# Causal attention with layer norms, then a quantised gated feed-forward block

A Trainium2 kernel in Tile, and a series of changes to it. Each change is traced through the code, then its result is given.

The attention part walks steps (batch, block of four heads, group of 512 queries). In each period PE forms one chunk of scores, ACT exponentiates it into `pT`, and one period later PE multiplies it by the values into `po`. PE also sums the denominators in `pd`, for `g > 0` at the step's last chunk and partly through an accumulating DMA into a `sum` tile. Row maxima run `LEAD = 12` periods ahead, and projections, transposes, masked terms and output rows are queued in `lanes` and `whole` and emitted by `fill` and `fill_whole`. In the attention part all five engines stand in `manual_schedule`, so each takes its instructions in the written order, while Tile adds the waits and releases a slot after the last access to its tile. The feed-forward part then runs gate, up and down products from `x2`, with split `F32R` operands if the weights pass `fits`, otherwise in `F32`.

## The inputs

The reference program's inputs, by name, type and shape:

~~~text
L0_attn_x: float32 [4, 1024, 512]
L0_attn_Wqkv: float32 [512, 1536]
L0_attn_bqkv: float32 [1536]
L0_attn_Wo: float32 [512, 512]
L0_attn_bo: float32 [512]
L0_ffn_gate_w: int32 [2048, 512]
L0_ffn_gate_scale: float32 [2048]
L0_ffn_up_w: int32 [2048, 512]
L0_ffn_up_scale: float32 [2048]
L0_ffn_down_w: int32 [512, 2048]
L0_ffn_down_scale: float32 [512]
~~~

## The kernel

This version passes the check below.

~~~python
import math
from contextlib import ExitStack
import concourse.bass as bass
import concourse.tile as tile
from concourse import mybir
from concourse.bass import ts
from concourse.masks import make_identity
from concourse._compat import with_exitstack
F32 = mybir.dt.float32
F32R = mybir.dt.float32r
BF16 = mybir.dt.bfloat16
I32 = mybir.dt.int32
AF = mybir.ActivationFunctionType
ALU = mybir.AluOpType
AX = mybir.AxisListType
P = 128
MASKED = -10000.0
ZERO_POINT = 128.0
EPS = 1e-5
EXACT = 4096.0 - ZERO_POINT
@with_exitstack
def tile_attn_ffn_sandwich(
    ctx: ExitStack,
    tc: tile.TileContext,
    x: bass.AP,
    wqkv: bass.AP,
    bqkv: bass.AP,
    wo: bass.AP,
    bo: bass.AP,
    gate_wt: bass.AP,
    gate_s: bass.AP,
    up_wt: bass.AP,
    up_s: bass.AP,
    down_wt: bass.AP,
    down_s: bass.AP,
    out: bass.AP,
):
    nc = tc.nc
    B, S, H = x.shape
    I = gate_wt.shape[1]
    HC = H // P
    D = 32
    HPB = P // D
    NJ = S // P
    NT = B * NJ
    IC = I // P
    GT = 4
    RSQ = 1.0 / math.sqrt(D)
    IB = 256
    pre = {}
    keep = ctx.enter_context(tc.tile_pool(name="keep", bufs=1))
    dram = ctx.enter_context(
        tc.tile_pool(name="between", bufs=1, space=bass.MemoryType.DRAM)
    )
    x2 = dram.tile([B, S, H], F32, tag="x2", name="x2")
    ident = keep.tile([P, P], F32, tag="ident", name="ident")
    make_identity(nc, ident)
    minus_half = keep.tile([P, 1], F32, tag="minus_half", name="minus_half")
    nc.gpsimd.memset(minus_half, -0.5)
    def mean_rstd(pool, tiles, name):
        n = len(tiles)
        mv = pool.tile([P, n, 2], F32, tag="mv", name=f"mv_{name}")
        for i, t in enumerate(tiles):
            st = pool.tile([P, 6], F32, tag="st", name=f"st_{name}_{i}")
            nc.vector.bn_stats(st, t)
            nc.vector.bn_aggr(mv[:, i, :], st)
        rs = pool.tile([P, n], F32, tag="rs", name=f"rs_{name}")
        nc.gpsimd.tensor_scalar_add(rs, mv[:, :, 1], EPS)
        nc.gpsimd.tensor_tensor(
            mv[:, :, 1], rs, minus_half.to_broadcast((P, n)), ALU.pow
        )
        return mv
    def normalized(dst, src, mv, i):
        nc.vector.tensor_scalar(
            dst, src, mv[:, i, 0:1], mv[:, i, 1:2], ALU.subtract, ALU.mult
        )
    with ExitStack() as actx:
        pctx = actx.enter_context(ExitStack())
        wproj = pctx.enter_context(tc.tile_pool(name="a_proj", bufs=1))
        pxn = pctx.enter_context(tc.tile_pool(name="a_xn", bufs=2))
        def right(name, bufs):
            return actx.enter_context(tc.tile_pool(name=name, bufs=bufs, side="right"))
        e1, e2, e3, p4 = right("a_e1", 1), right("a_e2", 2), right("a_e3", 3), right("a_4", 4)
        cpool = right("a_w", 1)
        p1, p2, p3 = right("a_1", 1), right("a_2", 2), right("a_3", 3)
        ppt = right("a_pt", 6)
        ps_st = actx.enter_context(
            tc.tile_pool(name="a_st", bufs=1, space=bass.MemoryType.PSUM)
        )
        ps_big = actx.enter_context(
            tc.tile_pool(name="a_big", bufs=2, space=bass.MemoryType.PSUM)
        )
        ps_acc = actx.enter_context(
            tc.tile_pool(name="a_acc", bufs=1, space=bass.MemoryType.PSUM)
        )
        wsrc = wqkv.rearrange("(c p) n -> p c n", p=P)
        w_in = {}
        def load_w(hb, parts):
            for which in parts:
                t = wproj.tile([P, HC, P], F32, tag=f"w{which}{hb}", name=f"w{which}{hb}")
                o = which * H + hb * P
                nc.scalar.dma_start(t, wsrc[:, :, o : o + P])
                w_in[which, hb] = t
        wo_sb = cpool.tile([P, HC, H], F32, tag="wo", name="wo_sb")
        b_sb = cpool.tile([P, 3 * HC], F32, tag="b_in", name="b_sb")
        bo_sb = e1.tile([P, H], F32, tag="bo", name="bo_sb")
        nc.scalar.dma_start(b_sb, bqkv)
        load_w(0, range(2))
        rest = [lambda: load_w(0, [2])]
        for hb in range(1, HC):
            rest += [lambda hb=hb, k=k: load_w(hb, [k]) for k in range(3)]
        rest += [
            lambda: nc.scalar.dma_start(wo_sb, wo.rearrange("(c p) n -> p c n", p=P)),
            lambda: nc.scalar.dma_start(bo_sb, bo.to_broadcast((P, H))),
        ]
        bq_sb = cpool.tile([P, HC], F32, tag="bq", name="bq_sb")
        nc.vector.tensor_scalar_mul(bq_sb, b_sb[:, :HC], RSQ)
        ident_bf = cpool.tile([P, P], BF16, tag="ident_bf", name="ident_bf")
        nc.vector.tensor_copy(ident_bf, ident)
        bound = cpool.tile([P, P], F32, tag="bound", name="bound")
        nc.gpsimd.memset(bound, 3.0e38)
        nc.gpsimd.affine_select(
            out=bound, in_=bound, compare_op=ALU.is_ge, fill=MASKED, base=0,
            pattern=[[-1, P]], channel_multiplier=1,
        )
        zero = cpool.tile([P, 1], F32, tag="zero", name="zero")
        nc.gpsimd.memset(zero, 0.0)
        masked = cpool.tile([P, 1], F32, tag="masked", name="masked")
        nc.gpsimd.memset(masked, MASKED)
        ones = cpool.tile([P, D], F32, tag="ones", name="ones")
        nc.gpsimd.memset(ones, 1.0)
        ones_bf = cpool.tile([P, P], BF16, tag="ones_bf", name="ones_bf")
        nc.gpsimd.memset(ones_bf, 1.0)
        sel = cpool.tile([P, P], BF16, tag="sel", name="sel")
        nc.gpsimd.memset(sel, 0.0)
        for h in range(HPB):
            nc.gpsimd.memset(sel[h * D : h * D + 3, h * D : (h + 1) * D], 1.0)
        behind = e1.tile([P, S], F32, tag="behind", name="behind")
        nc.gpsimd.iota(
            behind, pattern=[[-1, S]], base=S - 1, channel_multiplier=0,
            allow_small_or_imprecise_dtypes=True,
        )
        least = [
            cpool.tile([P, 4, HPB], F32, tag=f"least{g}", name=f"least{g}")
            for g in range(S // 512)
        ]
        for g, t in enumerate(least):
            nc.gpsimd.memset(t, -MASKED)
        nc.gpsimd.affine_select(
            out=least[-1], in_=least[-1], compare_op=ALU.is_gt, fill=3.0e38,
            base=4 * P - 1, pattern=[[-P, 4], [0, HPB]], channel_multiplier=-1,
        )
        wide = [
            cpool.tile([P, 4, HPB, D], BF16, tag=f"wide{k}", name=f"wide{k}")
            for k in range(2)
        ]
        for t in wide:
            nc.gpsimd.memset(t, 0.0)
        blocks = [
            src[r * P : (r + 1) * P, k * 512 : (k + 1) * 512]
            for src in (gate_wt, up_wt, down_wt)
            for r in range(src.shape[0] // P)
            for k in range(src.shape[1] // 512)
        ]
        fits = keep.tile([1, 1], I32, tag="fits", name="fits")
        greatest = keep.tile([P, len(blocks)], F32, tag="greatest", name="greatest")
        actx.enter_context(
            tc.manual_schedule(
                engines={
                    mybir.EngineType.PE, mybir.EngineType.Activation,
                    mybir.EngineType.DVE, mybir.EngineType.Pool, mybir.EngineType.SP,
                }
            )
        )
        G = S // 512
        steps = [(b, hb, g) for b in range(B) for hb in range(HC) for g in range(G)]
        at = {}
        n_periods = 0
        for step in steps:
            at[step] = n_periods
            n_periods += 4 * (step[2] + 1)
        LEAD = 12
        state = {}
        later = []
        def by_columns(out, pairs):
            for c, (lhsT, rhs) in enumerate(pairs):
                for k in range(P // D):
                    nc.tensor.matmul(
                        out[k * D : (k + 1) * D, :],
                        lhsT=lhsT[:, k * D : (k + 1) * D],
                        rhs=rhs,
                        start=(c == 0),
                        stop=(c == len(pairs) - 1),
                    )
        def maxima(step, jj, k, halves, alone=False):
            b, hb, g = step
            if ("nm", step) not in state:
                state["nm", step] = e3.tile(
                    [P, 2, 4, HPB], F32, tag="nm", name=f"nm_{b}_{hb}_{g}"
                )
            nm = state["nm", step]
            qT, kT = state["q", b, hb], state["k", b, hb]
            j = 4 * g + jj
            n = min((j + 1) * P - 512 * k, 512)
            for u in halves:
                pool, tag = (ps_st, "st") if alone and u else (ps_big, "big")
                sc = pool.tile(
                    [P, 2, 512], F32, tag=tag,
                    name=f"sc_{b}_{hb}_{j}_{k}_{u}",
                )
                for h in (2 * u, 2 * u + 1):
                    nc.tensor.matmul(
                        sc[:, h % 2, :n],
                        lhsT=qT[h * D : (h + 1) * D, ts(j, P)],
                        rhs=kT[h * D : (h + 1) * D, 512 * k : 512 * k + n],
                        start=True,
                        stop=True,
                    )
                if k == g:
                    nc.vector.tensor_tensor(
                        sc[:, :, n - P : n], sc[:, :, n - P : n],
                        bound.unsqueeze(1).to_broadcast((P, 2, P)), ALU.min,
                    )
                nc.vector.tensor_reduce(
                    nm[:, k, jj, 2 * u : 2 * u + 2], sc[:, :, :n], AX.X, ALU.max, negate=True
                )
        def shift_parts(step):
            g = step[2]
            nm = state["nm", step]
            m = nm[:, 0]
            if g:
                nc.vector.tensor_tensor(m, m, nm[:, 1], ALU.min)
            nc.vector.tensor_tensor(m, m, least[g], ALU.min)
            w = wide[g % 2]
            nc.vector.tensor_copy(w[:, :, :, 0], m)
            nc.vector.tensor_tensor(m, m, w[:, :, :, 0], ALU.subtract)
            nc.vector.tensor_copy(w[:, :, :, 1], m)
            nc.vector.tensor_tensor(w[:, :, :, 2], m, w[:, :, :, 1], ALU.subtract)
        def shift_rows(step):
            b, hb, g = step
            w = wide[g % 2]
            pm = ps_big.tile([P, 4, P], BF16, tag="big", name=f"pm_{b}_{hb}_{g}")
            for jj in range(4):
                nc.tensor.transpose(
                    pm[:, jj, :], w[:, jj].rearrange("p h d -> p (h d)"), ident_bf
                )
            mT = p2.tile([P, 512], BF16, tag="mT", name=f"mT_{b}_{hb}_{g}")
            nc.scalar.copy(mT, pm.rearrange("p j n -> p (j n)"))
            state["mT", step] = mT
        def masked_part(step):
            b, hb, g = step
            mT, vl = state["mT", step], state["vl", b, hb]
            pb = ps_big.tile([P, 512], F32, tag="big", name=f"pb_{b}_{hb}_{g}")
            nc.tensor.matmul(pb, lhsT=sel, rhs=mT, start=True, stop=True)
            t1 = e1.tile([P, 512], F32, tag="t1", name=f"t1_{b}_{hb}_{g}")
            nc.scalar.activation(t1, pb, AF.Exp, bias=masked)
            t2 = e1.tile([P, 512], F32, tag="t2", name=f"t2_{b}_{hb}_{g}")
            def counts():
                if g == G - 1:
                    nc.gpsimd.memset(t1[:, 511:512], 0.0)
                nc.gpsimd.tensor_tensor(t2, behind[:, ts(g, 512)], t1, ALU.mult)
            def sums():
                nc.gpsimd.tensor_tensor(t1, t1, vl[:, 512 * g + 1 : 512 * g + 513], ALU.mult)
            later.extend((counts, sums))
            state["extra", step] = t1, t2
        def weights(step, c, halves):
            b, hb, g = step
            qT, kT, mT = state["q", b, hb], state["k", b, hb], state["mT", step]
            q0 = max(c * P, 512 * g)
            n = 512 * (g + 1) - q0
            st = {}
            for u in halves:
                pool, tag = (ps_big, "big") if u and len(halves) > 1 else (ps_st, "st")
                st[u] = pool.tile([P, 2, 512], F32, tag=tag, name=f"st_{b}_{hb}_{g}_{c}_{u}")
            heads = [h for u in halves for h in (2 * u, 2 * u + 1)]
            for h in heads:
                nc.tensor.matmul(
                    st[h // 2][:, h % 2, :n],
                    lhsT=ones_bf[h * D : h * D + 3, :],
                    rhs=mT[h * D : h * D + 3, 512 - n :],
                    start=True,
                    stop=False,
                )
            for h in heads:
                nc.tensor.matmul(
                    st[h // 2][:, h % 2, :n],
                    lhsT=kT[h * D : (h + 1) * D, ts(c, P)],
                    rhs=qT[h * D : (h + 1) * D, q0 : q0 + n],
                    start=False,
                    stop=True,
                )
            for u in halves:
                to_sum = g > 0 and c == 0
                pT = (p2 if to_sum else ppt).tile(
                    [P, 2, 512], F32, tag="sum" if to_sum else "pT",
                    name=f"pT_{b}_{hb}_{g}_{c}_{u}",
                )
                if to_sum:
                    state["sum", step, u] = pT
                nc.scalar.activation(pT[:, :, :n], st[u][:, :, :n], AF.Exp)
                if c >= 4 * g:
                    nc.gpsimd.affine_select(
                        out=pT[:, :, :P], in_=pT[:, :, :P], compare_op=ALU.is_ge, fill=0.0,
                        base=0, pattern=[[0, 2], [1, P]], channel_multiplier=-1,
                    )
                state["pT", step, c, u] = pT
        def values(step, c):
            b, hb, g = step
            v = state["vt", b, hb]
            n = 512 * (g + 1) - max(c * P, 512 * g)
            first, last = c == 0, c == 4 * g + 3
            if first:
                for t in ("po", "pd"):
                    state[t] = ps_acc.tile([P, 512], F32, tag=t, name=f"{t}_{b}_{hb}_{g}")
            def product(t, pT, n, start, stop):
                for h in range(HPB):
                    nc.tensor.matmul(
                        state[t][h * D : (h + 1) * D, 512 - n :],
                        lhsT=v[:, c, h * D : (h + 1) * D] if t == "po" else ones,
                        rhs=pT[h // 2][:, h % 2, :n],
                        start=start,
                        stop=stop,
                    )
            pT = [state["pT", step, c, u] for u in range(2)]
            product("po", pT, n, first, last)
            if g == 0:
                product("pd", pT, n, first, last)
            elif c > 4 * g:
                waiting = state.setdefault(("pd", step), [])
                waiting.append((pT, n))
                if last:
                    total = [state.pop(("sum", step, u)) for u in range(2)]
                    waiting.insert(0, (total, 512))
                    for k, (t, n) in enumerate(waiting):
                        product("pd", t, n, k == 0, k == len(waiting) - 1)
        def add_up(step, c, u):
            if 0 < c <= 4 * step[2]:
                nc.gpsimd.dma_start(
                    state["sum", step, u], state["pT", step, c, u], accum_op=ALU.add
                )
        def finish(step):
            b, hb, g = step
            if g == 0:
                state["o", b, hb] = (p2 if hb < HC - 1 else p1).tile(
                    [P, S], F32, tag=f"o{hb}", name=f"o_{b}_{hb}"
                )
            o = state["o", b, hb]
            t1, t2 = state.pop(("extra", step))
            nc.vector.tensor_tensor(t2, state["pd"], t2, ALU.add)
            nc.vector.tensor_tensor(t1, state["po"], t1, ALU.add)
            def divide(k):
                nc.vector.reciprocal(t2[:, ts(k, P)], t2[:, ts(k, P)])
                nc.gpsimd.tensor_tensor(
                    o[:, ts(4 * g + k, P)], t1[:, ts(k, P)], t2[:, ts(k, P)], ALU.mult
                )
            for k in range(4):
                later.append(lambda k=k: divide(k))
        def ln_load(b, j):
            xr = e3.tile([P, H], F32, tag="xr", name=f"xr_{b}_{j}")
            nc.sync.dma_start(xr, x[b, j * P : (j + 1) * P, :])
            state["xr", b, j] = xr
        def ln_stats(b, j):
            state["mv", b, j] = mean_rstd(p4, [state["xr", b, j]], f"a{b}_{j}")
        def ln_norm(b, j):
            xn = e2.tile([P, H], F32, tag="xn", name=f"xn_{b}_{j}")
            normalized(xn, state.pop(("xr", b, j)), state.pop(("mv", b, j)), 0)
            state["xn", b, j] = xn
        def ln_turn(b, j):
            if j == 0:
                state["xnT", b] = pxn.tile([P, HC, S], F32, tag="xnT", name=f"xnT_{b}")
            xn = state.pop(("xn", b, j))
            pt = ps_big.tile([P, HC, P], F32, tag="big", name=f"xt_{b}_{j}")
            for c in range(HC):
                nc.tensor.transpose(pt[:, c, :], xn[:, ts(c, P)], ident)
            nc.scalar.copy(state["xnT", b][:, :, ts(j, P)], pt)
        def project(b, hb, which, q):
            xnT = state["xnT", b]
            name = "qkv"[which], b, hb
            if name not in state:
                state[name] = (p3 if which < 2 else p1).tile(
                    [P, S], F32, tag=f"in{which}", name=f"in_{b}_{hb}_{which}"
                )
            pq = ps_big.tile([P, 256], F32, tag="big", name=f"pq_{b}_{hb}_{which}_{q}")
            by_columns(pq, [(w_in[which, hb][:, c, :], xnT[:, c, ts(q, 256)]) for c in range(HC)])
            t = state[name][:, ts(q, 256)]
            if which == 0:
                nc.scalar.activation(t, pq, AF.Identity, bias=bq_sb[:, hb : hb + 1], scale=RSQ)
            else:
                bias = b_sb[:, which * HC + hb : which * HC + hb + 1]
                nc.scalar.activation(t, pq, AF.Identity, bias=bias)
        def turn_v(b, hb, half):
            if half == 0:
                state["vt", b, hb] = p2.tile([P, NJ, P], F32, tag="vt", name=f"vt_{b}_{hb}")
            vT = state["v", b, hb]
            pv = ps_big.tile([P, 4, P], F32, tag="big", name=f"pv_{b}_{hb}_{half}")
            for i in range(4):
                nc.tensor.transpose(pv[:, i, :], vT[:, ts(4 * half + i, P)], ident)
            nc.vector.tensor_copy(state["vt", b, hb][:, 4 * half : 4 * half + 4, :], pv)
        def later_v(b, hb):
            vl = e2.tile([P, S + 1], F32, tag="vl", name=f"vl_{b}_{hb}")
            state["vl", b, hb] = vl
            nc.gpsimd.memset(vl[:, S : S + 1], 0.0)
            nc.vector.tensor_tensor_scan(
                vl[:, S - 1 :: -1], state.pop(("v", b, hb))[:, ::-1],
                zero.to_broadcast((P, S)), 0.0, ALU.add, ALU.add,
            )
        def project_out(b, j, half):
            if half == 0:
                xo = e2.tile([P, H], F32, tag="xo", name=f"xo_{b}_{j}")
                nc.sync.dma_start(xo, x[b, j * P : (j + 1) * P, :])
                state["y"] = e2.tile([P, H], F32, tag="y", name=f"y_{b}_{j}"), xo
            y, xo = state["y"]
            py = ps_big.tile([P, 256], F32, tag="big", name=f"py_{b}_{j}_{half}")
            by_columns(
                py, [(state["o", b, c][:, ts(j, P)], wo_sb[:, c, ts(half, 256)]) for c in range(HC)]
            )
            nc.vector.tensor_tensor(y[:, ts(half, 256)], py, bo_sb[:, ts(half, 256)], ALU.add)
            if half == 1:
                state["ymv", b, j] = mean_rstd(p4, [y], f"o{b}_{j}"), y, xo
        def store_out(b, j):
            mv, y, xo = state.pop(("ymv", b, j))
            normalized(y, y, mv, 0)
            nc.gpsimd.tensor_tensor(xo, xo, y, ALU.add)
            nc.sync.dma_start(x2[b, j * P : (j + 1) * P, :], xo)
        def look_load(n):
            if n < len(blocks):
                state["look", n] = e2.tile([P, 512], I32, tag="look", name=f"look_{n}")
                nc.sync.dma_start(state["look", n], blocks[n])
        def look(n):
            nc.vector.tensor_reduce(
                greatest[:, n : n + 1], state.pop(("look", n)), AX.X, ALU.max,
                apply_absolute_value=True,
            )
            look_load(n + 1)
        def ffn_begin():
            pctx.close()
            pool = ctx.enter_context(tc.tile_pool(name="pre", bufs=1))
            tiles = {
                "gs": [P, IC], "us": [P, IC], "ds": [P, H], "rows": [P, GT, H],
                "hi": [P, HC, GT * P], "lo": [P, HC, GT * P],
                "g": [P, HC, IB], "u": [P, HC, IB], "d": [P, IB // P, H],
            }
            for k, shape in tiles.items():
                dtype = F32 if k in ("gs", "us", "ds", "rows") else F32R
                pre[k] = pool.tile(shape, dtype, tag=f"pre_{k}", name=f"pre_{k}")
            raw = actx.enter_context(tc.tile_pool(name="a_raw", bufs=1))
            for i in range(GT):
                nc.sync.dma_start(pre["rows"][:, i, :], x2[0, i * P : (i + 1) * P, :])
            for k, src in (
                ("g", gate_wt.rearrange("(c p) i -> p c i", p=P)[:, :, :IB]),
                ("u", up_wt.rearrange("(c p) i -> p c i", p=P)[:, :, :IB]),
                ("d", down_wt.rearrange("(k p) h -> p k h", p=P)[:, : IB // P, :]),
            ):
                state["raw", k] = raw.tile(tiles[k], I32, tag=f"raw_{k}", name=f"raw_{k}")
                nc.sync.dma_start(state["raw", k], src)
            nc.sync.dma_start(pre["gs"], gate_s)
            nc.sync.dma_start(pre["us"], up_s)
            nc.sync.dma_start(pre["ds"], down_s.to_broadcast((P, H)))
        def ffn_stage(i):
            if i < GT:
                row = pre["rows"][:, i, :]
                xn = e2.tile([P, H], F32, tag="xn", name=f"xn2_{i}")
                normalized(xn, row, mean_rstd(p4, [row], f"f{i}"), 0)
                state["xn2", i] = xn
            if i > 0:
                xn = state.pop(("xn2", i - 1))
                pt = ps_big.tile([P, HC, P], F32, tag="big", name=f"xt2_{i - 1}")
                for c in range(HC):
                    nc.tensor.transpose(pt[:, c, :], xn[:, ts(c, P)], ident)
                hi, lo = (pre[k][:, :, ts(i - 1, P)] for k in ("hi", "lo"))
                nc.scalar.copy(hi, pt)
                nc.vector.tensor_tensor(lo, pt, hi, ALU.subtract)
            if i < 3:
                k = "gud"[i]
                nc.vector.tensor_scalar_add(pre[k], state.pop(("raw", k)), -ZERO_POINT)
        def check_weights():
            pf = ps_big.tile([P, P], F32, tag="big", name="pf")
            most = p4.tile([P, 1], F32, tag="most", name="most")
            nc.vector.tensor_reduce(most, greatest, AX.X, ALU.max)
            nc.tensor.transpose(pf[:1, :], most, ident)
            top = p4.tile([1, 1], F32, tag="top", name="top")
            nc.vector.tensor_reduce(top, pf[:1, :], AX.X, ALU.max)
            nc.vector.tensor_scalar(fits, top, EXACT, None, ALU.is_le)
        FULL = 1.75
        lanes = {k: [] for k in ("qk", "v", "out")}
        whole = {k: [] for k in ("rows", "ln", "turn")}
        emitted = {}
        def put(lane, cost, due, ready, f, *args):
            lane.append((cost, due, ready, f, args))
        def count(what):
            emitted[what] = emitted.get(what, 0) + 1
        def in_piece(b, hb, which, q):
            project(b, hb, which, q)
            count(("v" if which == 2 else "qk", b, hb))
        def ln_stage(b, j):
            if j < NJ:
                ln_load(b, j)
            if 0 <= j - 1 < NJ:
                ln_stats(b, j - 1)
            if 0 <= j - 2 < NJ:
                ln_norm(b, j - 2)
            if 0 <= j - 3 < NJ:
                ln_turn(b, j - 3)
            count(("ln", b))
        def turn_piece(b, hb, half):
            turn_v(b, hb, half)
            if half:
                later_v(b, hb)
        def out_piece(b, j, half):
            if half == 0 and ("ymv", b, j - 1) in state:
                store_out(b, j - 1)
            project_out(b, j, half)
        NQ = S // 256
        for b in range(B):
            here, after = at[b, 0, 0], at[b, 0, 0] + n_periods // B
            for j in range(NJ + 3):
                put(whole["ln"], 0, here - 24, lambda p, t=here - 46: p >= t, ln_stage, b, j)
            for hb in range(HC):
                i = at[b, hb, 0]
                for q in range(NQ):
                    for which in range(2):
                        put(lanes["qk"], FULL, i - LEAD - 1,
                            lambda p, b=b, i=i: p >= i - 24 and emitted.get(("ln", b)) == NJ + 3,
                            in_piece, b, hb, which, q)
                early = 2 if (b, hb) == (B - 1, HC - 1) else 0
                for q in range(NQ):
                    put(lanes["v"], FULL, i - 4 - 2 * early,
                        lambda p, b=b, i=i - early:
                            p >= i - 11 and emitted.get(("ln", b)) == NJ + 3,
                        in_piece, b, hb, 2, q)
                for half in range(2):
                    put(whole["turn"], 0, i - 2,
                        lambda p, b=b, hb=hb, n=NQ // 2 * (half + 1):
                            emitted.get(("v", b, hb), 0) >= n,
                        turn_piece, b, hb, half)
            for j in range(NJ):
                for half in range(2):
                    due = after + (36 if b == B - 2 else 15)
                    put(lanes["out"], FULL, min(due, n_periods - 1 if j < 4 else n_periods + 9),
                        lambda p, t=after - 5 if j < 4 else after + 3: p >= t,
                        out_piece, b, j, half)
            put(lanes["out"], 0.1, due, lambda p: True, store_out, b, NJ - 1)
        def heads(of, p):
            return sorted(
                (lane[0][1], k) for k, lane in of.items() if lane and lane[0][2](p)
            )
        def piece(lane):
            cost, due, ready, f, args = lane.pop(0)
            f(*args)
            return cost
        spare = [0.0]
        def rate(p):
            may = sorted(w[:2][::-1] for lane in lanes.values() for w in lane if w[2](p))
            got = total = 0.0
            for due, cost in may:
                total += cost
                got = max(got, total / max(due + 1 - p, 1))
            return got
        def fill(p, most):
            while most > 0:
                ahead = heads(lanes, p)
                if not ahead:
                    spare[0] = min(spare[0], FULL)
                    return
                due, k = ahead[0]
                if spare[0] < lanes[k][0][0] / 2 and due > p:
                    return
                spare[0] -= piece(lanes[k])
                most -= 1
        def fill_whole(p):
            ahead = heads(whole, p)
            if ahead:
                piece(whole[ahead[0][1]])
            return bool(ahead)
        while emitted.get(("ln", 0)) != NJ + 3:
            piece(whole["ln"])
            if emitted["ln", 0] >= NJ:
                rest.pop(0)()
            turned = emitted["ln", 0] - 3
            if turned > 0 and turned % 2 == 0:
                for _ in range(2):
                    piece(lanes["qk"])
        assert emitted["qk", 0, 0] == 2 * NQ
        units = []
        for step in steps:
            g = step[2]
            units += [(step, jj, 0) for jj in range(4) if g]
            units += [(step, jj, g) for jj in (3, 2, 1, 0)]
        tiles = [(step, c) for step in steps for c in range(4 * (step[2] + 1))]
        looks = iter(range(len(blocks)))
        look_load(0)
        for p in range(-LEAD, n_periods + 1):
            unit = units[p + LEAD] if p + LEAD < len(units) else None
            now = tiles[p] if 0 <= p < n_periods else None
            before = tiles[p - 1] if p >= 1 else None
            spare[0] = max(spare[0], -FULL / 2) + rate(p)
            if rest:
                rest.pop(0)()
            for u in range(2):
                if now and (unit or u == 0):
                    weights(*now, [u] if unit else range(2))
                if unit and now:
                    maxima(*unit, [1 - u])
                elif unit and u == 0:
                    maxima(*unit, range(2), alone=True)
                if later:
                    later.pop(0)()
                if before:
                    add_up(*before, u)
                if u == 0:
                    if before:
                        values(*before)
                        if before[1] == 4 * before[0][2] + 3:
                            finish(before[0])
                    if not fill_whole(p) and (not now or now[1] - 4 * now[0][2] > 1):
                        fill(p, 1)
            if unit and unit[1:] == (0, unit[0][2]):
                shift_parts(unit[0])
                put(whole["rows"], 0, p, lambda q, p=p: q > p, shift_rows, unit[0])
            if now and now[1] == 1:
                put(whole["rows"], 0, p + 1, lambda q, p=p: q > p, masked_part, now[0])
            fill(p, 9)
            if p >= 0 and p % 4 != 3:
                n = next(looks, None)
                if n is not None:
                    look(n)
            if p > at[B - 1, HC - 1, 0] - LEAD and not pre and not (lanes["qk"] or lanes["v"]):
                ffn_begin()
                for i in range(GT + 1):
                    put(whole["ln"], 0, n_periods, lambda q, t=p + 3 + i: q >= t, ffn_stage, i)
                put(whole["ln"], 0, n_periods, lambda q: True, check_weights)
        for k in ("rows", "ln", "turn"):
            assert not whole[k], (k, len(whole[k]))
        while later:
            later.pop(0)()
        assert next(looks, None) is None and pre
        while lanes["out"]:
            piece(lanes["out"])
        assert not any(lanes.values()), lanes
    def ffn(exact):
        MM = F32R if exact else F32
        with ExitStack() as fctx:
            fctx.enter_context(
                tc.manual_schedule(
                    engines={
                        mybir.EngineType.PE, mybir.EngineType.Activation,
                        mybir.EngineType.DVE, mybir.EngineType.Pool,
                    }
                )
            )
            def pool(name, bufs, **kw):
                return fctx.enter_context(
                    tc.tile_pool(name=name, bufs=bufs, reuse_waits="tile", **kw)
                )
            wpool = pool("f_w", 1)
            p1 = pool("f_1", 1)
            p3 = pool("f_3", 3)
            p2 = pool("f_2", 2)
            p4 = pool("f_4", 4)
            spool = pool("f_stage", 3)
            e1 = pool("f_e", 1)
            ps_acc = pool("f_acc", 1, space=bass.MemoryType.PSUM)
            ps_gu = pool("f_gu", 4, space=bass.MemoryType.PSUM)
            gs_sb, us_sb, ds_sb = pre["gs"], pre["us"], pre["ds"]
            gw, uw, dw = [], [], []
            gsrc = gate_wt.rearrange("(c p) i -> p c i", p=P)
            usrc = up_wt.rearrange("(c p) i -> p c i", p=P)
            dsrc = down_wt.rearrange("(k p) h -> p k h", p=P)
            def load_blocks(k):
                for blocks, what, src, shape in (
                    (gw, "g", gsrc[:, :, ts(k, IB)], [P, HC, IB]),
                    (uw, "u", usrc[:, :, ts(k, IB)], [P, HC, IB]),
                    (dw, "d", dsrc[:, ts(k, IB // P), :], [P, IB // P, H]),
                ):
                    raw = spool.tile(shape, I32, tag="raw", name=f"raw_{what}{k}")
                    nc.sync.dma_start(raw, src)
                    w = wpool.tile(shape, MM, tag=f"{what}{k}", name=f"{what}{k}")
                    nc.vector.tensor_scalar_add(w, raw, -ZERO_POINT)
                    blocks.append(w)
            rows, means, xns, normed = {}, {}, {}, {}
            def load_rows(t0):
                b, j = divmod(t0, NJ)
                t = p2.tile([P, GT, H], F32, tag="x2", name=f"x2_{t0}")
                rows[t0] = [t[:, i, :] for i in range(GT)]
                for i, row in enumerate(rows[t0]):
                    nc.sync.dma_start(row, x2[b, (j + i) * P : (j + i + 1) * P, :])
            def layernorm_means(t0, tiles):
                mv = mean_rstd(p4, [rows[t0][i] for i in tiles], f"f{t0 + tiles[0]}")
                for k, i in enumerate(tiles):
                    means[t0 + i] = mv, k
            def layernorm_tile(t0, i):
                if i == 0:
                    if exact and t0 // GT % 2 == 0:
                        normed[t0] = [pre["hi"], pre["lo"]]
                    else:
                        normed[t0] = [
                            (p1 if exact else p2).tile(
                                [P, HC, GT * P], MM, tag=f"xnT2{k}", name=f"xnT2{k}_{t0}"
                            )
                            for k in range(1 + exact)
                        ]
                xn = p2.tile([P, H], F32, tag="xn2", name=f"xn2_{t0 + i}")
                normalized(xn, rows[t0][i], *means[t0 + i])
                xns[t0 + i] = xn
            def layernorm_turn(t0, i):
                xn = xns.pop(t0 + i)
                pt = ps_gu.tile([P, HC, P], F32, tag="gu", name=f"xt2_{t0 + i}")
                for c in range(HC):
                    nc.tensor.transpose(pt[:, c, :], xn[:, ts(c, P)], ident)
                parts = [t[:, :, ts(i, P)] for t in normed[t0]]
                nc.scalar.copy(parts[0], pt)
                if exact:
                    nc.vector.tensor_tensor(parts[1], pt, parts[0], ALU.subtract)
            def gate_up(t0, i):
                pg = ps_gu.tile([P, 512], F32, tag="gu", name=f"pg_{t0}_{i}")
                pu = ps_gu.tile([P, 512], F32, tag="gu", name=f"pu_{t0}_{i}")
                xnT = normed[t0]
                for dst, w in ((pg, gw), (pu, uw)):
                    for c in range(HC):
                        for k, part in enumerate(xnT):
                            nc.tensor.matmul(
                                dst,
                                lhsT=w[i * P // IB][:, c, ts(i % (IB // P), P)],
                                rhs=part[:, c, :],
                                start=(c == 0 and k == 0),
                                stop=(c == HC - 1 and k == len(xnT) - 1),
                            )
                s = p2.tile([P, 512], F32, tag="s", name=f"s_{t0}_{i}")
                nc.scalar.activation(s, pg, AF.Silu, scale=gs_sb[:, i : i + 1])
                h = (p2 if exact else p3).tile([P, 512], F32, tag="h", name=f"h_{t0}_{i}")
                nc.vector.scalar_tensor_tensor(
                    h, pu, us_sb[:, i : i + 1], s, ALU.mult, ALU.mult
                )
                if not exact:
                    return [h]
                parts = [
                    p3.tile([P, 512], F32R, tag=f"h{k}", name=f"h{k}_{t0}_{i}")
                    for k in range(2)
                ]
                nc.scalar.copy(parts[0], h)
                nc.vector.tensor_tensor(parts[1], h, parts[0], ALU.subtract)
                return parts
            acc = {}
            def down(t0, i, h, tiles=range(GT)):
                if i == 0:
                    acc[t0] = [
                        ps_acc.tile([P, H], F32, tag=f"acc{t}", name=f"acc_{t0}_{t}")
                        for t in range(GT)
                    ]
                for t in tiles:
                    for k, part in enumerate(h):
                        nc.tensor.matmul(
                            acc[t0][t],
                            lhsT=part[:, ts(t, P)],
                            rhs=dw[i * P // IB][:, i % (IB // P), :],
                            start=(i == 0 and k == 0),
                            stop=(i == IC - 1 and k == len(h) - 1),
                        )
            def empty(t0, i):
                if i == 0:
                    out_y[t0] = e1.tile([P, GT, H], F32, tag="y2", name=f"y2_{t0}"), {}
                nc.vector.tensor_tensor(out_y[t0][0][:, i, :], acc[t0][i], ds_sb, ALU.mult)
            def measure(t0, i):
                y, mv = out_y[t0]
                mv[i] = mean_rstd(p4, [y[:, i, :]], f"y{t0 + i}")
            def store(t0, i, last=False):
                y, mv = out_y[t0]
                b, j = divmod(t0 + i, NJ)
                normalized(y[:, i, :], y[:, i, :], mv[i], 0)
                add = nc.vector if last else nc.gpsimd
                add.tensor_tensor(y[:, i, :], y[:, i, :], rows[t0][i], ALU.add)
                nc.sync.dma_start(out[b, j * P : (j + 1) * P, :], y[:, i, :])
            out_y = {}
            if exact:
                for blocks, k in (gw, "g"), (uw, "u"), (dw, "d"):
                    blocks.append(pre[k])
                rows[0] = [pre["rows"][:, i, :] for i in range(GT)]
                normed[0] = [pre["hi"], pre["lo"]]
            else:
                load_rows(0)
                layernorm_means(0, range(GT))
                for i in range(GT):
                    layernorm_tile(0, i)
                    layernorm_turn(0, i)
                load_blocks(0)
            kept = []
            for t0 in range(0, NT, GT):
                for i in range(IC):
                    kept.append((t0, i, gate_up(t0, i)))
                    if t0 == 0 and i % 2 == 0 and i < IC - 2:
                        load_blocks(i // 2 + 1)
                    was, nxt = t0 - GT, t0 + GT
                    if was >= 0 and 1 <= i <= 2:
                        for t in (2 * i - 2, 2 * i - 1):
                            measure(was, t)
                    if was >= 0 and 2 <= i <= 5:
                        store(was, i - 2)
                    if nxt < NT and i == 5:
                        load_rows(nxt)
                    if nxt < NT and i == 7:
                        layernorm_means(nxt, range(GT))
                    if nxt < NT and 0 <= i - 9 < GT:
                        layernorm_turn(nxt, i - 9)
                    if nxt < NT and 0 <= i - 8 < GT:
                        layernorm_tile(nxt, i - 8)
                    if len(kept) > 1 and (nxt < NT or i < IC - 2):
                        done = kept.pop(0)
                        down(*done)
                        if done[1] == IC - 1:
                            for t in range(GT):
                                empty(done[0], t)
            t0 = NT - GT
            for t in range(GT + 1):
                if t < GT:
                    for step in kept[:-1]:
                        down(*step, [t])
                if t > 0:
                    down(*kept[-1], [t - 1])
                    if t > 1:
                        empty(t0, t - 2)
                        measure(t0, t - 2)
                    if t > 2:
                        store(t0, t - 3)
            empty(t0, GT - 1)
            measure(t0, GT - 1)
            store(t0, GT - 2)
            store(t0, GT - 1, last=True)
    all_fit = nc.values_load(fits, min_val=0, max_val=1)
    with tc.If(all_fit == 1) as branch:
        ffn(True)
    with branch.Else():
        ffn(False)
def kernel(**inputs):
    import numpy as np
    import concourse.bacc as bacc
    from concourse.bass_utils import run_bass_kernel_spmd
    a = {k: np.asarray(v) for k, v in inputs.items()}
    x = a["L0_attn_x"]
    columns = lambda v: np.ascontiguousarray(v.reshape(-1, P).T)
    row = lambda v: np.ascontiguousarray(v.reshape(1, -1))
    given = {
        "x": x,
        "wqkv": a["L0_attn_Wqkv"],
        "bqkv": columns(a["L0_attn_bqkv"]),
        "wo": a["L0_attn_Wo"],
        "bo": row(a["L0_attn_bo"]),
        "gate_wt": np.ascontiguousarray(a["L0_ffn_gate_w"].T),
        "gate_s": columns(a["L0_ffn_gate_scale"]),
        "up_wt": np.ascontiguousarray(a["L0_ffn_up_w"].T),
        "up_s": columns(a["L0_ffn_up_scale"]),
        "down_wt": np.ascontiguousarray(a["L0_ffn_down_w"].T),
        "down_s": row(a["L0_ffn_down_scale"]),
    }
    nc = bacc.Bacc("TRN2", target_bir_lowering=False, num_devices=1)
    arrays, args = {}, []
    for name, v in given.items():
        v = np.ascontiguousarray(v)
        arrays[f"in_{name}"] = v
        args.append(
            nc.dram_tensor(f"in_{name}", v.shape, mybir.dt.from_np(v.dtype), kind="ExternalInput").ap()
        )
    args.append(nc.dram_tensor("out_0", x.shape, F32, kind="ExternalOutput").ap())
    with tile.TileContext(nc) as tc:
        tile_attn_ffn_sandwich(tc, *args)
    r = run_bass_kernel_spmd(nc, [arrays], core_ids=[0])
    return r.results[0]["out_0"]
~~~

## The check

Each version is built for the chip and then run in the instruction-level simulator with its race detector on. The run must end, and the outputs must be finite and agree with the reference within bounds. A version can fail by a data race (a PSUM bank conflict among them), a semaphore race, a deadlock, NaN or inf, wrong values, a read of memory that it has not written, or a refusal by the build. The simulator fills memory that was never written with NaN and refuses most reads of bytes that still belong to an earlier tile. Tile gives a tile its slot at its first write; tiles of one tag take their slots in the order in which the code first writes them, while other ready work may be reordered; a deadlock over slots is found when the kernel is built.

## Change 1, to the kernel above

~~~diff
--- before.py
+++ after.py
@@ -328,11 +328,13 @@
             elif c > 4 * g:
                 waiting = state.setdefault(("pd", step), [])
                 waiting.append((pT, n))
-                if last:
-                    total = [state.pop(("sum", step, u)) for u in range(2)]
-                    waiting.insert(0, (total, 512))
+                if c > 4 * g + 1:
+                    if c == 4 * g + 2:
+                        total = [state.pop(("sum", step, u)) for u in range(2)]
+                        waiting.insert(0, (total, 512))
                     for k, (t, n) in enumerate(waiting):
-                        product("pd", t, n, k == 0, k == len(waiting) - 1)
+                        product("pd", t, n, c == 4 * g + 2 and k == 0, last)
+                    waiting.clear()
         def add_up(step, c, u):
             if 0 < c <= 4 * step[2]:
                 nc.gpsimd.dma_start(
@@ -397,7 +399,7 @@
                 nc.tensor.transpose(pv[:, i, :], vT[:, ts(4 * half + i, P)], ident)
             nc.vector.tensor_copy(state["vt", b, hb][:, 4 * half : 4 * half + 4, :], pv)
         def later_v(b, hb):
-            vl = e2.tile([P, S + 1], F32, tag="vl", name=f"vl_{b}_{hb}")
+            vl = e1.tile([P, S + 1], F32, tag="vl", name=f"vl_{b}_{hb}")
             state["vl", b, hb] = vl
             nc.gpsimd.memset(vl[:, S : S + 1], 0.0)
             nc.vector.tensor_tensor_scan(
~~~

The change starts the `pd` products of a `g > 0` step at `c == 4 * g + 2` instead of at the last chunk, and gives `vl` one slot instead of two. Two things are to be checked: whether every `sums` reading one `vl` is issued before `later_v` writes the next, and whether the `pd` group opens once, on a finished `sum`, and takes each `pT` once.

Head block (0,1) starts at i = 12, so its four value pieces are ready from p = 1. `spare` reaches 2.5, 2.7 and 0.9 at p = 1, 2, 3; at 1.75 a piece and a threshold of 0.875, one, two and one are emitted. `fill_whole` runs one item a period: `masked_part` of (0,0,0) at 2, the first turn at 3, `shift_rows` at 4, the second turn with `later_v` at 5. `masked_part` of (0,0,1) is put at 5 under `q > p`, so it runs at 6 and its `sums` at 7.

Pool's queue, a strict FIFO by the Trainium skill's page "PSUM — Partial Sum Buffer", holds the new `vl`'s memset ahead of that `sums`. The memset waits for the only slot, which `sums` must release; `sums` stands behind it. DVE stops at the scan, before the reductions that free both `big` slots, so `pb` gets none.

The `pd` group is sound: c = 6 opens on the sum of chunks 0 to 4 and adds 5 and 6, c = 7 closes it. The `vl` circle remains.

Verdict: it deadlocks.

Result: the version deadlocked.

~~~text
DeadlockException: Deadlock detected!
Tile look_6_1255 (needed by I-1256, InstDMACopy from kernel.py::430) is waiting for a slot of tag 'look' of pool 'a_e2' (bufs=2); all of that tag's slots are held by look_4_1134, look_5_1197.
Tile vl_0_1_1161 (needed by I-1162, InstMemset from kernel.py::404) is waiting for a slot of tag 'vl' of pool 'a_e1' (bufs=1); all of that tag's slots are held by vl_0_0_638.
Tile pb_0_0_1_1217 (needed by I-1218, InstMatmult from kernel.py::254) is waiting for a slot of tag 'big' of pool 'a_big' (bufs=2); all of that tag's slots are held by sc_0_1_5_0_0_1171, sc_0_1_6_0_1_1206.
If the tiles on a line above must be live at the same time, raise bufs= for their tag or give some of them another tag.
  line 865, in kernel: with tile.TileContext(nc) as tc:
~~~

## Change 2, to the kernel above

~~~diff
--- before.py
+++ after.py
@@ -252,16 +252,19 @@
             mT, vl = state["mT", step], state["vl", b, hb]
             pb = ps_big.tile([P, 512], F32, tag="big", name=f"pb_{b}_{hb}_{g}")
             nc.tensor.matmul(pb, lhsT=sel, rhs=mT, start=True, stop=True)
-            t1 = e1.tile([P, 512], F32, tag="t1", name=f"t1_{b}_{hb}_{g}")
+            t1 = e2.tile([P, 512], F32, tag="t1", name=f"t1_{b}_{hb}_{g}")
             nc.scalar.activation(t1, pb, AF.Exp, bias=masked)
-            t2 = e1.tile([P, 512], F32, tag="t2", name=f"t2_{b}_{hb}_{g}")
+            t2 = e2.tile([P, 512], F32, tag="t2", name=f"t2_{b}_{hb}_{g}")
             def counts():
                 if g == G - 1:
                     nc.gpsimd.memset(t1[:, 511:512], 0.0)
                 nc.gpsimd.tensor_tensor(t2, behind[:, ts(g, 512)], t1, ALU.mult)
             def sums():
                 nc.gpsimd.tensor_tensor(t1, t1, vl[:, 512 * g + 1 : 512 * g + 513], ALU.mult)
-            later.extend((counts, sums))
+            def shared():
+                sums()
+                count(("shared", step))
+            later.extend((counts, shared))
             state["extra", step] = t1, t2
         def weights(step, c, halves):
             b, hb, g = step
~~~

The change gives `t1` and `t2` two slots each and queues a wrapper `shared`, which runs `sums` and records the step in `emitted`, in place of `sums`. Two things are to be checked: whether the attention pools still fit SBUF beside `pre` and `a_raw` with the added slots, and whether `count`, when `shared` runs, names the later-defined function and its key disturbs no readiness test.

`project_out` covers H in two halves of 256 and `turn_v` covers S in two halves of four tiles, so H is 512 and S is 1024. In KiB per partition, `a_proj` takes 24 and `a_xn` 32 until `pctx.close()`. The right side takes `a_e1` 10, `a_e2` 24, `a_e3` 6.4, `a_w` 11.6, `a_1` 8, `a_2` 42, `a_3` 24 and `a_pt` 24. That is 206 before `keep` and the narrow tiles, and the Trainium skill's page "SBUF — State Buffer" leaves 208 usable.

`t1` and `t2` are 2 KiB each, so a second slot for both adds 4 and `a_e1` plus `a_e2` grow from 34 to 38. The pools ahead of `a_pt` then take 186, and `a_pt` finds at most 22 for its 24. Beside `pre` and `a_raw`, 50 in place of 56, the total would fit; the tighter moment is the earlier one.

`count` is defined before any `later.pop(0)()` runs, and the tests read only `"ln"`, `"v"` and `"qk"` keys, so `("shared", step)` disturbs none. The allocation still fails at `a_pt`.

Verdict: the build refuses it.

Result: the version was refused by the build.

~~~text
ValueError: Not enough space for pool "a_pt" with 24 kb per partition, max_allocated=0 in MemoryType.SB. There was 20.375 kb per partition left
  Pool allocated at kernel.py:82
  line 867, in kernel: tile_attn_ffn_sandwich(tc, *args)
~~~

## Change 3, to the kernel above

~~~diff
--- before.py
+++ after.py
@@ -83,7 +83,7 @@
         e1, e2, e3, p4 = right("a_e1", 1), right("a_e2", 2), right("a_e3", 3), right("a_4", 4)
         cpool = right("a_w", 1)
         p1, p2, p3 = right("a_1", 1), right("a_2", 2), right("a_3", 3)
-        ppt = right("a_pt", 6)
+        ppt = right("a_pt", 8)
         ps_st = actx.enter_context(
             tc.tile_pool(name="a_st", bufs=1, space=bass.MemoryType.PSUM)
         )
@@ -244,7 +244,7 @@
                 nc.tensor.transpose(
                     pm[:, jj, :], w[:, jj].rearrange("p h d -> p (h d)"), ident_bf
                 )
-            mT = p2.tile([P, 512], BF16, tag="mT", name=f"mT_{b}_{hb}_{g}")
+            mT = p3.tile([P, 512], BF16, tag="mT", name=f"mT_{b}_{hb}_{g}")
             nc.scalar.copy(mT, pm.rearrange("p j n -> p (j n)"))
             state["mT", step] = mT
         def masked_part(step):
@@ -252,9 +252,9 @@
             mT, vl = state["mT", step], state["vl", b, hb]
             pb = ps_big.tile([P, 512], F32, tag="big", name=f"pb_{b}_{hb}_{g}")
             nc.tensor.matmul(pb, lhsT=sel, rhs=mT, start=True, stop=True)
-            t1 = e1.tile([P, 512], F32, tag="t1", name=f"t1_{b}_{hb}_{g}")
+            t1 = e2.tile([P, 512], F32, tag="t1", name=f"t1_{b}_{hb}_{g}")
             nc.scalar.activation(t1, pb, AF.Exp, bias=masked)
-            t2 = e1.tile([P, 512], F32, tag="t2", name=f"t2_{b}_{hb}_{g}")
+            t2 = e2.tile([P, 512], F32, tag="t2", name=f"t2_{b}_{hb}_{g}")
             def counts():
                 if g == G - 1:
                     nc.gpsimd.memset(t1[:, 511:512], 0.0)
@@ -341,7 +341,7 @@
         def finish(step):
             b, hb, g = step
             if g == 0:
-                state["o", b, hb] = (p2 if hb < HC - 1 else p1).tile(
+                state["o", b, hb] = p2.tile(
                     [P, S], F32, tag=f"o{hb}", name=f"o_{b}_{hb}"
                 )
             o = state["o", b, hb]
~~~

The change raises `pT` to eight slots, `mT` to three, and `t1`, `t2` and the last head block's `o` tile to two each. Two things are to be checked: whether the enlarged right-side pools fit SBUF beside `a_proj` and `a_xn`, and later beside `pre` and `a_raw`, and whether every `o` tile keeps its slot until the last `project_out` that reads it.

With H = 512 and S = 1024, the KiB per partition before the diff are `a_proj` 24, `a_xn` 32, `a_e1` 10, `a_e2` 24, `a_e3` 6.4, `a_w` 11.6, `a_1` 8, `a_2` 42, `a_3` 24 and `a_pt` 24: 206 of the 208 usable, without `keep` and the narrow tiles.

The diff adds 2 each for `t1` and `t2`, 4 for the last `o` (4 in `a_1` becomes 8 in `a_2`) and 1 for `mT` (2 becomes 3). The pools ahead of `a_pt` rise from 182 to 191, leaving at most 17. `a_pt` is eight tiles of `[P, 2, 512]` F32, 4 each, and asks for 32. The later stage, with `pre` and `a_raw` at 50 in place of 56, would total 217 and exceed SBUF too, but `a_pt` is placed while `a_proj` and `a_xn` are open.

An `o` tile on two slots is overwritten two batches, 96 periods, later. Its `out_piece` readers fall due within 36 periods of the batch's end, so that place holds. The lack of room for `a_pt` stops the build.

Verdict: the build refuses it.

Result: the version was refused by the build.

~~~text
ValueError: Not enough space for pool "a_pt" with 32 kb per partition, max_allocated=0 in MemoryType.SB. There was 15.375 kb per partition left
  Pool allocated at kernel.py:82
  line 864, in kernel: tile_attn_ffn_sandwich(tc, *args)
~~~

## Change 4, to the kernel above

~~~diff
--- before.py
+++ after.py
@@ -83,7 +83,7 @@
         e1, e2, e3, p4 = right("a_e1", 1), right("a_e2", 2), right("a_e3", 3), right("a_4", 4)
         cpool = right("a_w", 1)
         p1, p2, p3 = right("a_1", 1), right("a_2", 2), right("a_3", 3)
-        ppt = right("a_pt", 6)
+        ppt = right("a_pt", 8)
         ps_st = actx.enter_context(
             tc.tile_pool(name="a_st", bufs=1, space=bass.MemoryType.PSUM)
         )
@@ -252,9 +252,9 @@
             mT, vl = state["mT", step], state["vl", b, hb]
             pb = ps_big.tile([P, 512], F32, tag="big", name=f"pb_{b}_{hb}_{g}")
             nc.tensor.matmul(pb, lhsT=sel, rhs=mT, start=True, stop=True)
-            t1 = e1.tile([P, 512], F32, tag="t1", name=f"t1_{b}_{hb}_{g}")
+            t1 = e2.tile([P, 512], F32, tag="t1", name=f"t1_{b}_{hb}_{g}")
             nc.scalar.activation(t1, pb, AF.Exp, bias=masked)
-            t2 = e1.tile([P, 512], F32, tag="t2", name=f"t2_{b}_{hb}_{g}")
+            t2 = e2.tile([P, 512], F32, tag="t2", name=f"t2_{b}_{hb}_{g}")
             def counts():
                 if g == G - 1:
                     nc.gpsimd.memset(t1[:, 511:512], 0.0)
@@ -341,7 +341,7 @@
         def finish(step):
             b, hb, g = step
             if g == 0:
-                state["o", b, hb] = (p2 if hb < HC - 1 else p1).tile(
+                state["o", b, hb] = p2.tile(
                     [P, S], F32, tag=f"o{hb}", name=f"o_{b}_{hb}"
                 )
             o = state["o", b, hb]
~~~

The change raises `pT` from six slots to eight and gives `t1`, `t2` and the last head block's `o` tile two slots each. Two things are to be checked: whether the larger right-side pools fit SBUF beside `a_proj` and `a_xn`, and later beside `pre` and `a_raw`, and whether each `t1` and `t2` keeps its slot until the last `divide` that reads it.

In KiB per partition, with H = 512 and S = 1024, the left side holds `a_proj` 24 and `a_xn` 32. Before the diff the right side holds `a_e1` 10, `a_e2` 24, `a_e3` 6.4, `a_w` 11.6, `a_1` 8, `a_2` 42, `a_3` 24 and `a_pt` 24. The sum is 206 of 208 usable, with `keep` and the narrow tiles still to count.

Moving `t1` and `t2` to `e2` adds 4, and moving the last `o` from one slot to two adds 4. The pools ahead of `a_pt` grow from 182 to 190, which leaves at most 18. Eight `pT` tiles of 4 ask for 32. With `pre` and `a_raw` at 50 the later total would be 216, also too much, but `a_pt` is refused first.

`t1` and `t2` are safe. Step (0,0,0) fills them from p = 2, `finish` comes at 4 and its four `divide` calls are popped by p = 6; on two slots the third step's `masked_part`, at 14, is the next user. Space for `a_pt` is what is missing.

Verdict: the build refuses it.

Result: the version was refused by the build.

~~~text
ValueError: Not enough space for pool "a_pt" with 32 kb per partition, max_allocated=0 in MemoryType.SB. There was 16.375 kb per partition left
  Pool allocated at kernel.py:82
  line 864, in kernel: tile_attn_ffn_sandwich(tc, *args)
~~~

## Change 5, to the kernel above

~~~diff
--- before.py
+++ after.py
@@ -83,7 +83,7 @@
         e1, e2, e3, p4 = right("a_e1", 1), right("a_e2", 2), right("a_e3", 3), right("a_4", 4)
         cpool = right("a_w", 1)
         p1, p2, p3 = right("a_1", 1), right("a_2", 2), right("a_3", 3)
-        ppt = right("a_pt", 6)
+        ppt = right("a_pt", 5)
         ps_st = actx.enter_context(
             tc.tile_pool(name="a_st", bufs=1, space=bass.MemoryType.PSUM)
         )
@@ -252,9 +252,9 @@
             mT, vl = state["mT", step], state["vl", b, hb]
             pb = ps_big.tile([P, 512], F32, tag="big", name=f"pb_{b}_{hb}_{g}")
             nc.tensor.matmul(pb, lhsT=sel, rhs=mT, start=True, stop=True)
-            t1 = e1.tile([P, 512], F32, tag="t1", name=f"t1_{b}_{hb}_{g}")
+            t1 = e2.tile([P, 512], F32, tag="t1", name=f"t1_{b}_{hb}_{g}")
             nc.scalar.activation(t1, pb, AF.Exp, bias=masked)
-            t2 = e1.tile([P, 512], F32, tag="t2", name=f"t2_{b}_{hb}_{g}")
+            t2 = e2.tile([P, 512], F32, tag="t2", name=f"t2_{b}_{hb}_{g}")
             def counts():
                 if g == G - 1:
                     nc.gpsimd.memset(t1[:, 511:512], 0.0)
@@ -290,13 +290,7 @@
                     stop=True,
                 )
             for u in halves:
-                to_sum = g > 0 and c == 0
-                pT = (p2 if to_sum else ppt).tile(
-                    [P, 2, 512], F32, tag="sum" if to_sum else "pT",
-                    name=f"pT_{b}_{hb}_{g}_{c}_{u}",
-                )
-                if to_sum:
-                    state["sum", step, u] = pT
+                pT = ppt.tile([P, 2, 512], F32, tag="pT", name=f"pT_{b}_{hb}_{g}_{c}_{u}")
                 nc.scalar.activation(pT[:, :, :n], st[u][:, :, :n], AF.Exp)
                 if c >= 4 * g:
                     nc.gpsimd.affine_select(
@@ -312,36 +306,20 @@
             if first:
                 for t in ("po", "pd"):
                     state[t] = ps_acc.tile([P, 512], F32, tag=t, name=f"{t}_{b}_{hb}_{g}")
-            def product(t, pT, n, start, stop):
+            pT = [state.pop(("pT", step, c, u)) for u in range(2)]
+            for t in ("po", "pd"):
                 for h in range(HPB):
                     nc.tensor.matmul(
                         state[t][h * D : (h + 1) * D, 512 - n :],
                         lhsT=v[:, c, h * D : (h + 1) * D] if t == "po" else ones,
                         rhs=pT[h // 2][:, h % 2, :n],
-                        start=start,
-                        stop=stop,
+                        start=first,
+                        stop=last,
                     )
-            pT = [state["pT", step, c, u] for u in range(2)]
-            product("po", pT, n, first, last)
-            if g == 0:
-                product("pd", pT, n, first, last)
-            elif c > 4 * g:
-                waiting = state.setdefault(("pd", step), [])
-                waiting.append((pT, n))
-                if last:
-                    total = [state.pop(("sum", step, u)) for u in range(2)]
-                    waiting.insert(0, (total, 512))
-                    for k, (t, n) in enumerate(waiting):
-                        product("pd", t, n, k == 0, k == len(waiting) - 1)
-        def add_up(step, c, u):
-            if 0 < c <= 4 * step[2]:
-                nc.gpsimd.dma_start(
-                    state["sum", step, u], state["pT", step, c, u], accum_op=ALU.add
-                )
         def finish(step):
             b, hb, g = step
             if g == 0:
-                state["o", b, hb] = (p2 if hb < HC - 1 else p1).tile(
+                state["o", b, hb] = p2.tile(
                     [P, S], F32, tag=f"o{hb}", name=f"o_{b}_{hb}"
                 )
             o = state["o", b, hb]
@@ -605,8 +583,6 @@
                     maxima(*unit, range(2), alone=True)
                 if later:
                     later.pop(0)()
-                if before:
-                    add_up(*before, u)
                 if u == 0:
                     if before:
                         values(*before)
~~~

The change forms `pd` by matmuls over every `pT`, dropping the `sum` tiles and `add_up`, and sets `pT` to five slots and `t1`, `t2` and every `o` tile to two. Two things are to be checked: whether `values` releases `pT` tiles early enough for `weights` to run on five slots, and whether `po` and `pd` each accumulate every chunk exactly once between `first` and `last`.

`weights` writes two `pT` tiles per chunk, so chunk n's are tiles 2n and 2n + 1 of the tag. On five slots, 2n takes the slot of 2n - 5, from chunk n - 3, and 2n + 1 that of 2n - 4, from chunk n - 2. The readers of chunk n - 2 are the matmuls of `values(*before)`, written in period n - 1, while `weights` for chunk n is written in period n. Every release thus precedes the write that needs it, and no engine waits on a later instruction of its own.

`before` is `tiles[p - 1]` for p from 1 to `n_periods`, so each chunk reaches `values` once and `state.pop` takes its pair once. At c = 0, n is 512, so `start=first` opens all columns. `po` and `pd` fill a bank each, and head h writes 32 partitions, one quadrant; a start clears bits only in its bank and quadrants, as the Trainium skill's page "PSUM — Partial Sum Buffer" states. Later chunks add until `last`.

SBUF drops 4 KiB: `sum` gives 8, `pT` 4; `t1`, `t2` and `o` take 8.

Verdict: it passes the check.

Result: the version passed the check.

## Change 6, on top of change 5

~~~diff
--- before.py
+++ after.py
@@ -244,7 +244,7 @@
                 nc.tensor.transpose(
                     pm[:, jj, :], w[:, jj].rearrange("p h d -> p (h d)"), ident_bf
                 )
-            mT = p2.tile([P, 512], BF16, tag="mT", name=f"mT_{b}_{hb}_{g}")
+            mT = p3.tile([P, 512], BF16, tag="mT", name=f"mT_{b}_{hb}_{g}")
             nc.scalar.copy(mT, pm.rearrange("p j n -> p (j n)"))
             state["mT", step] = mT
         def masked_part(step):
~~~

The change moves `mT` from the two-slot pool `p2` to the three-slot pool `p3`. Two things are to be checked: whether the right-side pools with the extra `mT` slot fit SBUF beside the left-side pools at every point, `ffn_begin` included, and whether each `mT` keeps its slot until the last `weights` and `masked_part` of its step have read it.

`mT` is `[P, 512]` BF16, 1 KiB per partition, so two slots in `a_2` become three in `a_3`, a net 1. With H = 512 and S = 1024 the pools in KiB are `a_proj` and `a_xn` 56, `a_e1` 6, `a_e2` 32, `a_e3` 6.4, `a_w` 11.6, `a_1` 4, `a_2` 40, `a_3` 27 and `a_pt` 20. They total 203 of 208, leaving 5 for `keep` and the narrow tiles. `ffn_begin` closes the 56 and opens `pre` and `a_raw`, 50 plus the two scale columns, so that stage is smaller.

For head block hb, counted on from the first, `shift_rows` writes `mT` at periods 12hb - 8 (g = 0) and 12hb (g = 1). On three slots the first reuses the tile of (hb - 2, 1), last read by `weights` at 12hb - 13. The second reuses that of (hb - 1, 0), last read at 12hb - 9.

Both `masked_part` readers were queued earlier in the first-in first-out `rows` list, so they precede these writes as well. Each ACT copy waits only for work already written ahead of it.

Verdict: it passes the check.

Result: the version passed the check.

## Change 7, to the kernel above

~~~diff
--- before.py
+++ after.py
@@ -252,9 +252,9 @@
             mT, vl = state["mT", step], state["vl", b, hb]
             pb = ps_big.tile([P, 512], F32, tag="big", name=f"pb_{b}_{hb}_{g}")
             nc.tensor.matmul(pb, lhsT=sel, rhs=mT, start=True, stop=True)
-            t1 = e1.tile([P, 512], F32, tag="t1", name=f"t1_{b}_{hb}_{g}")
+            t1 = e2.tile([P, 512], F32, tag="t1", name=f"t1_{b}_{hb}_{g}")
             nc.scalar.activation(t1, pb, AF.Exp, bias=masked)
-            t2 = e1.tile([P, 512], F32, tag="t2", name=f"t2_{b}_{hb}_{g}")
+            t2 = e2.tile([P, 512], F32, tag="t2", name=f"t2_{b}_{hb}_{g}")
             def counts():
                 if g == G - 1:
                     nc.gpsimd.memset(t1[:, 511:512], 0.0)
@@ -397,7 +397,7 @@
                 nc.tensor.transpose(pv[:, i, :], vT[:, ts(4 * half + i, P)], ident)
             nc.vector.tensor_copy(state["vt", b, hb][:, 4 * half : 4 * half + 4, :], pv)
         def later_v(b, hb):
-            vl = e2.tile([P, S + 1], F32, tag="vl", name=f"vl_{b}_{hb}")
+            vl = e1.tile([P, S + 1], F32, tag="vl", name=f"vl_{b}_{hb}")
             state["vl", b, hb] = vl
             nc.gpsimd.memset(vl[:, S : S + 1], 0.0)
             nc.vector.tensor_tensor_scan(
~~~

The change gives `t1` and `t2` two slots each and `vl` one slot instead of two. Two things are to be checked: whether every `sums` that reads one head block's `vl` is issued before `later_v` writes the next head block's, and whether the attention pools with these slot counts still fit SBUF beside `pre` and `a_raw`.

Step (0,1,0) begins at period 12, and the value pieces of head block (0,1) are ready from p = 1. With `spare` at 2.5, 2.7 and 0.9 and 1.75 a piece, `fill` emits one, two and one of them at p = 1, 2, 3. `fill_whole` then runs the first turn at 3, `shift_rows` at 4 and the second turn, which calls `later_v`, at 5. `masked_part` of (0,0,1) is put at 5 with `q > p`; it runs at 6, its `counts` is popped later in 6 and its `sums` at 7.

Both the memset of the new `vl` and that `sums` are Pool work, the memset first. `vl` has one slot, held by (0,0) until `sums` has read `vl[:, 512 * g + 1 : 512 * g + 513]` for g = 1. The memset waits for `sums`, and `sums` cannot pass the memset. DVE's scan waits too, ahead of the reductions holding the two `big` slots that `pb` needs.

SBUF balances: `a_e1` keeps 10 KiB (`bo` 2, `behind` 4, `vl` 4) and `a_e2` 24 (six tags of 2, twice). Only the slot circle stops it.

Verdict: it deadlocks.

Result: the version deadlocked.

~~~text
DeadlockException: Deadlock detected!
Tile look_6_1255 (needed by I-1256, InstDMACopy from kernel.py::428) is waiting for a slot of tag 'look' of pool 'a_e2' (bufs=2); all of that tag's slots are held by look_4_1134, look_5_1197.
Tile vl_0_1_1161 (needed by I-1162, InstMemset from kernel.py::402) is waiting for a slot of tag 'vl' of pool 'a_e1' (bufs=1); all of that tag's slots are held by vl_0_0_638.
Tile pb_0_0_1_1217 (needed by I-1218, InstMatmult from kernel.py::254) is waiting for a slot of tag 'big' of pool 'a_big' (bufs=2); all of that tag's slots are held by sc_0_1_5_0_0_1171, sc_0_1_6_0_1_1206.
If the tiles on a line above must be live at the same time, raise bufs= for their tag or give some of them another tag.
  line 863, in kernel: with tile.TileContext(nc) as tc:
~~~

## Change 8, on top of change 5

~~~diff
--- before.py
+++ after.py
@@ -375,7 +375,7 @@
                 nc.tensor.transpose(pv[:, i, :], vT[:, ts(4 * half + i, P)], ident)
             nc.vector.tensor_copy(state["vt", b, hb][:, 4 * half : 4 * half + 4, :], pv)
         def later_v(b, hb):
-            vl = e2.tile([P, S + 1], F32, tag="vl", name=f"vl_{b}_{hb}")
+            vl = e1.tile([P, S + 1], F32, tag="vl", name=f"vl_{b}_{hb}")
             state["vl", b, hb] = vl
             nc.gpsimd.memset(vl[:, S : S + 1], 0.0)
             nc.vector.tensor_tensor_scan(
~~~

The change moves `vl` from the two-slot pool `e2` to the one-slot pool `e1`. Two things are to be checked: whether the `sums` of a head block's last step stands ahead of the next `later_v` memset in Pool's order, and whether that order also holds for the last head block of the last batch, whose value pieces start earlier by `early = 2`.

`vl` of head block (0,0) is read by the `sums` of both its steps, g = 0 and g = 1. `masked_part` of (0,0,1) is put at p = 5, the period of its chunk c = 1, under `q > p`; `fill_whole` runs it at 6, and `later` yields its `sums` at 7. The value pieces of (0,1), with i = 12, are ready at 1, and `spare` of 2.5, 2.7 and 0.9 emits all four by p = 3. The turns take the free periods 3 and 5, so `later_v` writes its memset at 5.

Pool therefore meets the memset of `vl` (0,1) before that `sums`. One slot is held by `vl` (0,0), the memset waits for its release, and the releasing `sums` is queued behind the memset. DVE is held at the scan into the new `vl`, with the reductions that would free both `big` slots behind it, so the matmul into `pb` cannot start either.

For the last head block, `early = 2` moves ready two periods and due four periods forward and leaves `masked_part` of the block before it where it was, so the shift is toward the same inversion. The first pair already closes the circle.

Verdict: it deadlocks.

Result: the version deadlocked.

~~~text
DeadlockException: Deadlock detected!
Tile look_6_1261 (needed by I-1262, InstDMACopy from kernel.py::406) is waiting for a slot of tag 'look' of pool 'a_e2' (bufs=2); all of that tag's slots are held by look_4_1134, look_5_1201.
Tile vl_0_1_1165 (needed by I-1166, InstMemset from kernel.py::380) is waiting for a slot of tag 'vl' of pool 'a_e1' (bufs=1); all of that tag's slots are held by vl_0_0_638.
Tile pb_0_0_1_1224 (needed by I-1225, InstMatmult from kernel.py::254) is waiting for a slot of tag 'big' of pool 'a_big' (bufs=2); all of that tag's slots are held by sc_0_1_5_0_0_1175, sc_0_1_6_0_1_1210.
If the tiles on a line above must be live at the same time, raise bufs= for their tag or give some of them another tag.
  line 839, in kernel: with tile.TileContext(nc) as tc:
~~~
